# Set-attention neighbour aggregation for a graph network, with layer normalization

A Trainium2 kernel in raw Bass, and a series of changes to it. Each change is traced through the code, then its result is given.

The DVE first locates each node's edge range: a sampling loop over `ITS` tiles counts into `count1`, and a second loop refines the result in `windows` that the Pool queue gathers in two halves. The main part then runs as a software pipeline over `OCTETS` octets of nodes, in which `steps` issues straight steps up to `LOOP_FROM`, a loop of eight steps per group, and a straight tail up to `END`. In each step Pool gathers rows into one of the eight slots of `gathered`, PE transposes and multiplies into the PSUM banks `B_QH` to `B_SEED`, ScalarE copies and exponentiates, and the DVE forms masks, softmax statistics and residuals. Each stage works on the octet that lies its lag `L_...` behind the newest one, and `has`, `has_batch` and `has_iteration` decide whether that octet exists and, for the last two, whether it opens a batch or an iteration. Its hand-overs, between engines and from one DVE instruction to the next, are ordered by semaphores whose counts are computed from the octet, batch, iteration or round.

## The inputs

The reference program's inputs, by name, type and shape:

~~~text
x: float32 [12500, 64]
src: int32 [400000]
dst: int32 [400000]
L0_gnn_w_lin: float32 [64, 64]
L0_gnn_b_lin: float32 [64]
L0_gnn_enc_in_w: float32 [64, 192]
L0_gnn_enc_in_b: float32 [192]
L0_gnn_enc_out_w: float32 [64, 64]
L0_gnn_enc_out_b: float32 [64]
L0_gnn_enc_ff_w: float32 [64, 64]
L0_gnn_enc_ff_b: float32 [64]
L0_gnn_pma_lin_w: float32 [64, 64]
L0_gnn_pma_lin_b: float32 [64]
L0_gnn_pma_seed: float32 [1, 64]
L0_gnn_pma_in_w: float32 [64, 192]
L0_gnn_pma_in_b: float32 [192]
L0_gnn_pma_out_w: float32 [64, 64]
L0_gnn_pma_out_b: float32 [64]
L0_gnn_pma_ff_w: float32 [64, 64]
L0_gnn_pma_ff_b: float32 [64]
L0_gnn_dec_in_w: float32 [64, 192]
L0_gnn_dec_in_b: float32 [192]
L0_gnn_dec_out_w: float32 [64, 64]
L0_gnn_dec_out_b: float32 [64]
L0_gnn_dec_ff_w: float32 [64, 64]
L0_gnn_dec_ff_b: float32 [64]
~~~

## The kernel

This version passes the check below. Parts that the changes do not touch are left out, as marked.

~~~python
from contextlib import ExitStack
import concourse.bass as bass
from concourse import mybir
ALU = mybir.AluOpType
ACT = mybir.ActivationFunctionType
F32 = mybir.dt.float32
I32 = mybir.dt.int32
BF16 = mybir.dt.bfloat16
AX_X = mybir.AxisListType.X
P = 128
D = 64
DEG = 32
QUADS = P // DEG
OCT = 8
PAIRS = OCT // 2
OCTS_PER_IT = P // (QUADS * OCT)
TILES_PER_IT = OCT * OCTS_PER_IT
RING = 8
ROW = 4 * D
MASKED = -3.0e38
FLT_MAX = 3.4028234663852886e38
EPS = 1e-5
SAMPLES = 625
HALF = 7
CHUNK = 7
L_SCORES = 1
L_MASK = 2
L_SOFTMAX = 3
L_NORM = 4
L_ATTEND = 5
L_FF = 6
L_PMA = 7
L_BACK = 8
L_SEED = 12
L_SEED_T = 13
L_WEIGHTS = 14
L_POOL = 15
L_DEC1 = 16
L_DEC2 = 17
L_OUT = 18
class Step:
    def __init__(self, group, at, octets):
        self.group, self.at, self.looped, self.octets = group, at, not isinstance(group, int), octets
    def octet(self, lag):
        return self.group * 8 + (self.at - lag)
    def batch(self, lag):
        return self.group * 4 + (self.at - lag) // 2
    def iteration(self, lag):
        return self.group * 2 + (self.at - lag) // 4
    def round(self, lag):
        return self.group + (self.at - lag) // RING
    def slot(self, lag, n):
        return (self.at - lag) % n
    def has(self, lag):
        return self.looped or 0 <= self.at - lag < self.octets
    def has_batch(self, lag):
        return (self.at - lag) % 2 == 0 and (self.looped or 0 <= self.at - lag < self.octets)
    def has_iteration(self, lag):
        return (self.at - lag) % 4 == 0 and (self.looped or 0 <= self.at - lag < self.octets)
def wait(eng, sem, count):
    if isinstance(count, int) and count <= 0:
        return
    eng.wait_ge(sem, count)
def wait_apart(eng, sem, count, passed):
    if isinstance(count, int) and count <= 0:
        return
    eng.wait_ge(sem, count)
    if not isinstance(count, int):
        eng.sem_inc(passed, 1)
def gnn_kernel(nc, a, out):
    x, src, dst = a["x"], a["src"], a["dst"]
    w = {k[len("L0_gnn_"):]: v for k, v in a.items() if k.startswith("L0_gnn_")}
    N, E = x.shape[0], src.shape[0]
    ITS = -(-N // P)
    NPAD = ITS * P
    LAST = N - (ITS - 1) * P
    OCTETS = ITS * OCTS_PER_IT
    WINDOW = E // SAMPLES
    CHUNKS = ITS // CHUNK
    BLOCK = E // 125
    assert x.shape[1] == D and SAMPLES * WINDOW == E and ITS % (2 * HALF) == 0 and ITS % (2 * CHUNK) == 0
    assert BLOCK % WINDOW == 0 and 125 * BLOCK == E
    PER_ROW = BLOCK // WINDOW
    LOOP_FROM = L_OUT + 2
    GROUPS = (OCTETS - LOOP_FROM) // RING
    LOOP_TO = LOOP_FROM + RING * GROUPS
    END = OCTETS + L_OUT
    with ExitStack() as ctx:
        def sb(name, shape, dt=F32):
            return ctx.enter_context(nc.sbuf_tensor(name, shape, dt))
        def sem(name):
            return ctx.enter_context(nc.semaphore(name))
        table = nc.dram_tensor("node_table", (NPAD, ROW), F32).ap()
        dst_rows = nc.dram_tensor("dst_rows", (SAMPLES, WINDOW), F32).ap()
        dst_samples = nc.dram_tensor("dst_samples", (1, SAMPLES), F32).ap()
        src_padded = nc.dram_tensor("src_padded", (E + D, 1), I32).ap()
        gathered = sb("gathered", [P, RING, OCT * ROW])
        probs_diag = sb("probs_diag", [P, 2, 2 * OCT, P])
        qT = sb("qT", [P, 2, 512])
# ... lines 100 to 105 left out
        empty = sb("empty", [P, 512])
        scores = sb("scores", [P, 512])
        probs = sb("probs", [P, 2, 512])
        top = sb("top", [P, 16])
        total = sb("total", [P, 16])
        share = sb("share", [P, 16])
# ... lines 112 to 116 left out
        empty2 = sb("empty2", [P, P])
        scores2 = sb("scores2", [P, P])
        top2 = sb("top2", [P, QUADS])
        total2 = sb("total2", [P, QUADS])
# ... lines 121 to 133 left out
        ident = sb("ident", [P, P])
        shift = scores[:, P:3 * P].rearrange("p (a b) -> p a b", a=2)
        seed_perm = empty[:, :].rearrange("p (a b) -> p a b", a=QUADS)
        pool_perm = scores[:, 0:P]
        quad_of = sb("quad_of", [P, QUADS])
        tile_of = sb("tile_of", [P, OCT])
# ... lines 140 to 159 left out
        COLS = ["b_lin", "ff_b", "pma_b", "seed", "bq2", "bk2", "bv2", "bo2", "bff2", "bv3", "bo3", "bff3",
                "qs", "b1", "b3", "c2"]
        col = {n: i for i, n in enumerate(COLS)}
        def c_(n, rows_=D):
            return cols[0:rows_, col[n]:col[n] + 1]
# ... lines 165 to 190 left out
        ps = ctx.enter_context(nc.psum_tensor("ps", [P, 8, 512], F32))
        B_QH, B_KX, B_S, B_AV, B_FF, B_POOL, B_SEED = 0, 1, 2, 4, 5, 6, 7
# ... lines 193 to 258 left out
        def steps(eng, body):
            for t in range(LOOP_FROM):
                body(Step(0, t, OCTETS))
            with eng.Fori(0, GROUPS) as group:
                for k in range(RING):
                    body(Step(group, LOOP_FROM + k, OCTETS))
            for t in range(LOOP_TO, END + 1):
                body(Step(0, t, OCTETS))
        WEIGHT_LOADS = []
        def vec(name, lo=0, hi=D):
            return w[name][lo:hi].rearrange("(n o) -> n o", o=1)
        def load(dst_ap, src_ap):
            WEIGHT_LOADS.append((dst_ap, src_ap))
# ... lines 272 to 296 left out
        DIAG_LOADS = [(ff_diag[0:D, 0:D], w["enc_ff_w"]), (ff_diag[D:P, D:P], w["enc_ff_w"]),
                      (pma_diag[0:D, 0:D], w["pma_lin_w"]), (pma_diag[D:P, D:P], w["pma_lin_w"])]
        ALL_WEIGHTS = 16 * (len(WEIGHT_LOADS) + len(DIAG_LOADS))
        @block.sync
        def _(sp):
# ... lines 302 to 311 left out
            sp.wait_ge(dst_out, 16)
            sp.dma_start(sample_f, dst_samples.broadcast_to((P, SAMPLES))).then_inc(samples_in, 16)
            sp.dma_start(dst_rows.rearrange("(p n) m -> p (n m)", p=125), dst_f).then_inc(dst_out, 16)
            sp.wait_ge(dve_zero, 1)
            for d_, s_ in DIAG_LOADS:
                sp.dma_start(d_, s_).then_inc(w_in, 16)
            def load_chunk(c, b):
                sp.dma_start(xin[:, b], x[bass.ds(c * (CHUNK * P), CHUNK * P), :].rearrange(
                    "(t p) d -> p t d", p=P)).then_inc(x_in[b], 16)
            def store_chunk(c, b):
                sp.dma_start(table[bass.ds(c * (CHUNK * P), CHUNK * P), :].rearrange("(t p) n -> p t n", p=P),
                             trow[:, b].rearrange("p (t n) -> p t n", t=CHUNK)).then_inc(tab_out[b], 16)
# ... lines 324 to 368 left out
        ROWS_LOADED = 16 * (QUADS + sum(1 for q in range(QUADS) if LAST > q * DEG))
# ... lines 370 to 376 left out
            def one_where_zero(view, pattern, base, mult=1):
                nc.gpsimd.affine_select(out=view, in_=view, compare_op=ALU.not_equal, fill=1.0, base=base,
                                        pattern=pattern, channel_multiplier=mult).then_inc(pool_cst, 1)
# ... lines 380 to 387 left out
            def gather_windows(table_ap, size, index, ready, target, landed):
                with pool.Fori(0, ITS // (2 * HALF)) as g:
                    for h in range(2):
                        wait_apart(pool, ready, g * 2 + (h + 1), pool_passed)
                        for t in range(HALF):
                            pool.indirect_dma_start(
                                out=target[:, h, t, 0:size], out_offset=None, in_=table_ap,
                                in_offset=bass.IndirectOffsetOnAxis(ap=index[:, h, t:t + 1], axis=0),
                            ).then_inc(landed[h], 16)
# ... lines 397 to 403 left out
            def step(s):
                if not s.has(0):
                    return
                wait_apart(pool, av_ps, s.octet(RING - 1), pool_passed)
                wait_apart(pool, idx_ready, s.octet(-1), pool_passed)
                for t in range(OCT):
                    pool.indirect_dma_start(
                        out=gathered[:, s.slot(0, RING), t * ROW:(t + 1) * ROW], out_offset=None, in_=table,
                        in_offset=bass.IndirectOffsetOnAxis(ap=idx[:, s.slot(0, RING), t:t + 1], axis=0),
                    ).then_inc(g_in[s.slot(0, RING)], 16)
            steps(pool, step)
        @block.tensor
        def _(pe):
# ... lines 417 to 463 left out
            def turn(s, c, bank):
                for p in range(PAIRS):
                    lo = 2 * p * ROW + c
                    mm = pe.transpose(ps[:, bank, p * P:(p + 1) * P],
                                      gathered[:, s.slot(0, RING), lo:lo + 2 * ROW - 3:4], ident[:, :])
                return mm
            def step(s):
                if s.has(0):
                    wait(pe, h_sb, s.octet(0))
                    pe.wait_ge(g_in[s.slot(0, RING)], s.round(0) * (16 * OCT) + 16 * OCT)
                    turn(s, 0, B_QH).then_inc(q_ps, 1)
                    wait(pe, back_sb, s.octet(L_BACK))
                    turn(s, 1, B_KX).then_inc(k_ps, 1)
                if s.has(L_PMA):
                    wait(pe, xb_sb, s.octet(L_PMA - 1))
                    pe.matmul(ps[:, B_FF, :], pma_diag[:, :], xb[:, s.slot(L_PMA, 2), :], start=True, stop=True
                              ).then_inc(pma_ps, 1)
                if s.has_iteration(L_POOL):
                    wait(pe, weights2_ok, s.iteration(L_POOL) + 1)
                    wait(pe, y_ok, s.iteration(L_POOL))
                    wait(pe, back_sb, s.octet(L_POOL - OCTS_PER_IT))
                    for c in range(OCTS_PER_IT):
                        mm = pe.matmul(ps[DEG * c:DEG * c + DEG, B_POOL, :],
                                       weights2[:, c].rearrange("p t a -> p (t a)"),
                                       xp_rows[:, (s.slot(L_POOL, RING) + c) % RING, :], start=True, stop=True)
                    mm.then_inc(pool_ps, 1)
                if s.has(L_ATTEND):
                    if s.slot(L_ATTEND, 2) == 0:
                        wait(pe, p_diag, s.batch(L_ATTEND) * 4 + 4)
                    wait(pe, h2_sb, s.octet(L_ATTEND))
                    for p in range(PAIRS):
# ... lines 495 to 501 left out
                    mm.then_inc(av_ps, 1)
                if s.has(L_SCORES):
                    if s.slot(L_SCORES, 2) == 0:
                        wait(pe, s_sb, s.batch(L_SCORES))
                    wait(pe, k_sb, s.octet(L_SCORES - 1))
                if s.has(0):
                    wait(pe, q_sb, s.octet(-1))
                    turn(s, 2, B_QH).then_inc(h_ps, 1)
                if s.has(L_SCORES):
                    par = s.slot(L_SCORES, 2)
                    for p in range(PAIRS):
# ... lines 513 to 520 left out
                    mm.then_inc(s_ps, 1)
                if s.has_iteration(L_DEC1):
                    fin_op(s, L_DEC1, 1, pooledT_ok, ps_fin[0:D, :], mats["wvo2"], pooledT)
                if s.has_iteration(L_DEC2):
                    fin_op(s, L_DEC2, 3, pvec_ok, ps_fin[0:D, :], mats["wvo3"], pvec)
                if s.has_iteration(L_OUT):
                    if s.has_iteration(L_WEIGHTS):
                        wait(pe, weights2_ok, s.iteration(L_WEIGHTS) + 1)
                    wait_apart(pe, decr_ok, s.iteration(L_OUT) + 1, pe_passed)
                    pe.transpose(ps_fin[:, 0:D], decr[:, :], ident[0:D, 0:D]).then_inc(fin_ps, 1)
                if s.has(L_FF):
                    wait(pe, xp_sb, s.octet(L_FF))
                    wait(pe, h2_sb, s.octet(L_FF - 1))
                    pe.matmul(ps[:, B_FF, :], ff_diag[:, :], h2[:, s.slot(L_FF, 2), :], start=True, stop=True
                              ).then_inc(ff_ps, 1)
                if s.has(L_BACK):
                    if s.has(0):
                        wait(pe, k_sb, s.octet(-1))
                    else:
                        wait(pe, back_sb, s.octet(L_BACK))
                    wait(pe, xp_sb, s.octet(L_BACK - 1))
                    for p in range(PAIRS):
                        mm = pe.transpose(ps[:, B_KX, p * P:(p + 1) * P],
                                          xp[:, s.slot(L_BACK, 2), p * P:(p + 1) * P], ident[:, :])
                    mm.then_inc(back_ps, 1)
                    c = s.slot(L_BACK, OCTS_PER_IT)
                    if c == 0:
                        wait(pe, s2_sb, s.iteration(L_BACK))
                    for p in range(PAIRS):
                        mm = pe.matmul(ps_seed[DEG * c:DEG * c + DEG, :], seed_u[:, 6 - 2 * p:38 - 2 * p],
                                       xp[:, s.slot(L_BACK, 2), p * P:(p + 1) * P],
                                       start=(p == 0), stop=(p == PAIRS - 1))
                    mm.then_inc(seed_ps, 1)
                if s.has_iteration(L_POOL):
                    wait_apart(pe, pooled_ok, s.iteration(L_POOL) + 1, pe_passed)
                    pe.transpose(ps_fin[0:D, :], pooled[:, :], ident[:, :]).then_inc(fin_ps, 1)
                if s.has_iteration(L_DEC1):
                    fin_op(s, L_DEC1, 2, hid1_ok, ps_fin[0:D, :], mats["p_ff"], hid1)
                if s.has_iteration(L_DEC2):
                    fin_op(s, L_DEC2, 4, hid2_ok, ps_fin[0:D, :], mats["d_ff"], hid2)
                if s.has_iteration(L_SEED_T):
                    wait(pe, p2_norm, s.iteration(L_SEED_T) + 1)
                    pe.transpose(ps_seedT, scores2[:, :], ident[:, :]).then_inc(seedT_ps, 1)
            def fin_op(s, lag, n, ready, out_, lhs, rhs):
                wait_apart(pe, ready, s.iteration(lag) + 1, pe_passed)
                pe.matmul(out_, lhs[:, :], rhs[:, :], start=True, stop=True).then_inc(fin_ps, 1)
            steps(pe, step)
        @block.scalar
        def _(act):
            def copy(o, i):
                return nc.scalar.activation(o, i, ACT.Copy)
            act.wait_ge(dst_in, 16)
            copy(sample_own[:, :], dst_i[:, 0:BLOCK:WINDOW]).then_inc(dst_cast, 1)
            copy(dst_f, dst_i).then_inc(dst_cast, 1)
            act.wait_ge(w_in, ALL_WEIGHTS)
            act.wait_ge(dve_zero, 1)
            def table_chunk(g, b):
                n = g * 2 + (b + 1)
                act.wait_ge(t_xT, n)
                copy(xinT, ps_xT).then_inc(t_xTc, 1)
                act.wait_ge(t_node, n)
                nc.scalar.activation(nodeT[0:D, :], ps_node, ACT.Identity, bias=c_("b_lin")).then_inc(t_nodec, 1)
                act.wait_ge(t_row, n)
                wait(act, tab_out[b], g * 16)
                copy(trow[:, b, :], ps_row).then_inc(t_rowc, 1)
            table_chunk(0, 0)
            table_chunk(0, 1)
            with act.Fori(1, CHUNKS // 2) as g:
                table_chunk(g, 0)
                table_chunk(g, 1)
            def step(s):
                if s.has(0):
                    act.wait_ge(q_ps, s.octet(-1))
                    wait(act, s_ps, s.octet(1))
                    copy(qT[:, s.slot(0, 2), :], ps[:, B_QH, :]).then_inc(q_sb, 1)
                    act.wait_ge(k_ps, s.octet(-1))
                    copy(kT[:, s.slot(0, 2), :], ps[:, B_KX, :]).then_inc(k_sb, 1)
                if s.has_iteration(L_SEED_T):
                    wait(act, s2_diff, s.iteration(L_SEED_T) + 1)
                    nc.scalar.activation(scores2[:, :], scores2[:, :], ACT.Exp).then_inc(p2_exp, 1)
                if s.has(L_PMA):
                    act.wait_ge(pma_ps, s.octet(L_PMA - 1))
                    wait(act, seed_ps, s.octet(L_PMA + 1))
                    nc.scalar.activation(xp[:, s.slot(L_PMA, 2), :], ps[:, B_FF, :], ACT.Relu,
                                         bias=c_("pma_b", P)).then_inc(xp_sb, 1)
                if s.has(0):
                    act.wait_ge(h_ps, s.octet(-1))
                    wait(act, h2_sb, s.octet(RING - 1))
                    copy(hT[:, s.slot(0, RING), :], ps[:, B_QH, :]).then_inc(h_sb, 1)
                if s.has_batch(L_SOFTMAX):
                    wait(act, s_diff, s.batch(L_SOFTMAX) + 1)
                    wait(act, p_diag, s.batch(L_SOFTMAX + 2) * 4)
                    nc.scalar.activation(probs[:, s.slot(L_SOFTMAX, 4) // 2, :], scores[:, :], ACT.Exp
                                         ).then_inc(p_exp, 1)
                if s.has_iteration(L_DEC1):
                    wait(act, fin_ps, s.iteration(L_DEC1) * 6 + 1)
                    copy(pooledT[:, :], ps_fin[0:D, :]).then_inc(pooledT_ok, 1)
                    wait(act, fin_ps, s.iteration(L_DEC1) * 6 + 2)
                    nc.scalar.activation(hid1[:, :], ps_fin[0:D, :], ACT.Identity, bias=c_("b1")).then_inc(hid1_ok, 1)
                if s.has_iteration(L_DEC2):
                    wait(act, fin_ps, s.iteration(L_DEC2) * 6 + 4)
                    nc.scalar.activation(hid2[:, :], ps_fin[0:D, :], ACT.Identity, bias=c_("b3")).then_inc(hid2_ok, 1)
                if s.has(L_BACK):
                    act.wait_ge(back_ps, s.octet(L_BACK - 1))
                    wait(act, pool_ps, s.iteration(L_BACK) - 1)
                    copy(xp_rows[:, s.slot(L_BACK, RING), :], ps[:, B_KX, :]).then_inc(back_sb, 1)
            steps(act, step)
            act.wait_ge(ln_ok, 5)
            nc.scalar.activation(lnv[:, 3, :], lnv[:, 2, :], ACT.Sqrt, bias=eps[:, 0:1], scale=1.0).then_inc(ln_std, 1)
        @block.vector
        def _(dve):
            V = nc.vector
            chained = [0]
            def link(ins):
                chained[0] += 1
                ins.then_inc(dve_chain, 1)
                dve.wait_ge(dve_chain, chained[0])
# ... lines 638 to 642 left out
            V.memset(seed_u[:, :], 0.0)
            V.memset(row_i[:, :], 0)
            V.memset(start_i[:, :], 0)
            V.memset(idx_all[:, ITS * DEG:], 0)
            V.memset(starts[:, ITS:ITS + 1], float(E))
            V.memset(eps[:, :], EPS)
            V.memset(rows[:, ITS - 1, :], 0.0).then_inc(dve_zero, 1)
            dve.wait_ge(pool_cst, 2)
            V.tensor_copy(iota_j[:, :], iota_ji[:, :])
            link(V.tensor_copy(node_f[:, :], node_i[:, :]))
            dve.wait_ge(samples_in, 16)
            with dve.Fori(0, ITS) as m:
                V.tensor_scalar(junk[:, 0:SAMPLES], sample_f, node_f[:, bass.ds(m, 1)], None, ALU.is_lt, ALU.add,
                                accum_out=count1[:, bass.ds(m, 1)]).then_inc(sampled, 1)
                dve.wait_ge(sampled, m + 1)
            link(V.tensor_scalar(row_f[:, :], count1[:, :], -1.0, 0.0, ALU.add, ALU.max))
            link(V.tensor_copy(row_i[:, 0:ITS], row_f[:, :]))
            V.tensor_copy(win_idx[:, :, :], row_i[:, 0:2 * HALF].rearrange("p (h t) -> p h t", h=2)
                          ).then_inc(win_idx_ready, 2)
            marked = [0]
            def mark(ins):
                marked[0] += 1
                ins.then_inc(prep, 1)
                dve.wait_ge(prep, marked[0])
            dve.wait_ge(w_in, ALL_WEIGHTS)
            dve.wait_ge(pool_cst, 2 + 3 + 2 * QUADS)
            V.tensor_reduce(quad_of[:, :], ident[:, :].rearrange("p (a j) -> p a j", j=DEG), AX_X, ALU.add)
            V.tensor_reduce(tile_of[:, :], ident[:, :].rearrange("p (c t a) -> p t c a", c=QUADS, t=OCT),
                            mybir.AxisListType.XY, ALU.add)
# ... lines 672 to 682 left out
            mark(V.tensor_scalar(c_("qs"), ps[0:D, 3, 0:1], c_("bq2"), D ** -0.5,
                                 ALU.add, ALU.mult))
            mark(V.tensor_copy(wide[:, :], c_("qs").broadcast_to((D, P))))
            dve.wait_ge(prep_pe, 10)
            V.tensor_copy(seed_u[0:D, 6:7], ps[0:D, 4, 0:1])
# ... lines 688 to 693 left out
            mark(V.tensor_copy(wide[:, D:2 * D], ps[0:D, 1, 0:D]))
            for t, n in ((ff_diag, P), (mats["p_ff"], D), (mats["d_ff"], D)):
                V.tensor_tensor(t[:, :], t[:, :], ident[0:n, 0:n], ALU.add)
            dve.wait_ge(prep_pe, 12)
            V.tensor_copy(mats["wvo2"][:, :], ps[0:D, 6, 0:D])
            mark(V.tensor_tensor(mats["wvo3"][:, :], ps[0:D, 7, 0:D], ident[0:D, 0:D], ALU.add))
            link(V.memset(borrowed, 0.0))
            with dve.Fori(0, ITS // (2 * HALF)) as g:
                for h in range(2):
                    dve.wait_ge(win_in[h], g * (16 * HALF) + 16 * HALF)
                    for t in range(HALF):
                        m = g * (2 * HALF) + (h * HALF + t)
                        V.tensor_scalar(junk[:, 0:WINDOW], windows[:, h, t, :], node_f[:, bass.ds(m, 1)], None,
                                        ALU.is_lt, ALU.add, accum_out=below[:, bass.ds(m, 1)]).then_inc(searched, 1)
                        dve.wait_ge(searched, m + 1)
                    V.tensor_copy(win_idx[:, h, :], row_i[:, bass.ds(g * (2 * HALF) + (h + 2) * HALF, HALF)]
                                  ).then_inc(win_idx_ready, 1)
            link(V.scalar_tensor_tensor(starts[:, 0:ITS], row_f[:, :], float(WINDOW), below[:, :], ALU.mult, ALU.add))
            link(V.tensor_copy(start_i[:, 0:ITS], starts[:, 0:ITS]))
            V.tensor_copy(sidx[:, :, :], start_i[:, 0:2 * HALF].rearrange("p (h t) -> p h t", h=2)
                          ).then_inc(sidx_ready, 2)
            dve.wait_ge(shifted, 1)
            V.tensor_tensor(counts[:, :], ps[:, 0, 0:ITS], starts[:, 0:ITS], ALU.subtract).then_inc(counted, 1)
            dve.wait_ge(counted, 1)
            link(V.tensor_scalar(counts_b[:, :], counts[:, :], float(DEG), None, ALU.min))
            V.transpose(count_slot[:, :].rearrange("p (m b) -> p m b", b=DEG),
                        counts_b[:, :].unsqueeze(2).broadcast_to((P, ITS, DEG)))
            dve.wait_ge(permuted, 1)
            for q in range(QUADS):
                V.tensor_copy(count_seed[:, :, q], ps[:, 1, q * P:q * P + ITS])
            link(V.tensor_scalar(nonempty[:, :], ps[:, 2, 0:ITS], 0.0, None, ALU.is_gt))
            with dve.Fori(0, ITS // (2 * HALF)) as g:
                for h in range(2):
                    dve.wait_ge(swin_in[h], g * (16 * HALF) + 16 * HALF)
                    V.tensor_copy(src_all[:, bass.ds(g * (2 * HALF * DEG) + h * HALF * DEG, HALF * DEG)],
                                  src_win[:, h].rearrange("p t n -> p (t n)")).then_inc(src_copied, 1)
                    V.tensor_copy(sidx[:, h, :], start_i[:, bass.ds(g * (2 * HALF) + (h + 2) * HALF, HALF)]
                                  ).then_inc(sidx_ready, 1)
            dve.wait_ge(src_copied, ITS // HALF)
            link(V.transpose(idx_all[:, 0:ITS * DEG], src_all))
            V.tensor_copy(idx[:, :, :].rearrange("p s t -> p (s t)"), idx_all[:, 0:RING * OCT]
                          ).then_inc(idx_ready, RING)
            def by_slot(ap):
                return ap.rearrange("p (t j) -> p t j", j=DEG)
            iota_slots = iota_j[:, :].unsqueeze(1).broadcast_to((P, 2, DEG))
            def step(s):
                if s.has_batch(L_SOFTMAX):
                    n = s.batch(L_SOFTMAX)
                    dve.wait_ge(s_ps, s.octet(L_SOFTMAX - 2))
                    dve.wait_ge(mask_ok, n + 1)
                    wait(dve, p_exp, n)
                    V.scalar_tensor_tensor(scores[:, :].rearrange("p (h n) -> p h n", h=2),
                                           empty[:, :].rearrange("p (h n) -> p h n", h=2), MASKED, ps_scores,
                                           ALU.mult, ALU.add).then_inc(s_sb, 1)
                if s.has_iteration(L_DEC2):
                    m = s.iteration(L_DEC2)
                    wait(dve, fin_ps, m * 6 + 3)
                    V.scalar_tensor_tensor(pvec[:, :], ps_fin[0:D, :], c_("bff2"), hid1[:, :], ALU.add, ALU.max
                                           ).then_inc(pvec_ok, 1)
                if s.has_batch(L_SOFTMAX):
                    n = s.batch(L_SOFTMAX)
                    dve.wait_ge(s_sb, n + 1)
                    V.tensor_reduce(top[:, :], by_slot(scores[:, :]), AX_X, ALU.max).then_inc(s_top, 1)
                if s.has_batch(L_NORM):
                    pr = probs[:, s.slot(L_NORM, 4) // 2, :]
                    n = s.batch(L_NORM)
                    dve.wait_ge(p_exp, n + 1)
                    V.tensor_reduce(total[:, :], by_slot(pr), AX_X, ALU.add).then_inc(p_sum, 1)
                if s.has(L_ATTEND):
                    wait(dve, av_ps, s.octet(L_ATTEND - 1))
                    wait(dve, h_sb, s.octet(L_ATTEND - 1))
                    wait(dve, ff_ps, s.octet(L_ATTEND + 1))
                    V.tensor_tensor(h2[:, s.slot(L_ATTEND, 2), :], ps[:, B_AV, :],
                                    hT[:, s.slot(L_ATTEND, RING), :], ALU.add).then_inc(h2_sb, 1)
                if s.has_batch(L_SOFTMAX):
                    dve.wait_ge(s_top, n + 1)
                    V.tensor_tensor(by_slot(scores[:, :]), by_slot(scores[:, :]),
                                    top[:, :].unsqueeze(2).broadcast_to((P, 16, DEG)), ALU.subtract
                                    ).then_inc(s_diff, 1)
                if s.has_batch(L_NORM):
                    dve.wait_ge(p_sum, n + 1)
                    V.reciprocal(share[:, :], total[:, :]).then_inc(p_share, 1)
                if s.has_iteration(L_OUT):
                    out_rows(s)
                if s.has_iteration(L_WEIGHTS):
                    wait(dve, seedT_ps, s.iteration(L_WEIGHTS) + 1)
                    wait(dve, pool_ps, s.iteration(L_WEIGHTS))
                    V.tensor_tensor(
                        weights2[:, :, :, :],
                        ps_seedT.rearrange("p (c t) -> p c t", c=OCTS_PER_IT)[:, :, 0:OCT].unsqueeze(3).broadcast_to(
                            (P, OCTS_PER_IT, OCT, QUADS)),
                        quad_of[:, :].unsqueeze(1).unsqueeze(1).broadcast_to((P, OCTS_PER_IT, OCT, QUADS)),
                        ALU.mult).then_inc(weights2_ok, 1)
                if s.has_batch(L_NORM):
                    dve.wait_ge(p_share, n + 1)
                    V.tensor_tensor(by_slot(pr), by_slot(pr), share[:, :].unsqueeze(2).broadcast_to((P, 16, DEG)),
                                    ALU.mult).then_inc(p_norm, 1)
                if s.has(L_FF):
                    wait(dve, ff_ps, s.octet(L_FF - 1))
                    wait(dve, pma_ps, s.octet(L_FF + 1))
                    V.scalar_tensor_tensor(xb[:, s.slot(L_FF, 2), :], ps[:, B_FF, :], c_("ff_b", P),
                                           h2[:, s.slot(L_FF, 2), :], ALU.add, ALU.max).then_inc(xb_sb, 1)
                if s.has_batch(L_NORM):
                    dve.wait_ge(p_norm, n + 1)
                    wait(dve, av_ps, s.octet(L_NORM + 2))
                    for q in range(QUADS):
                        lo = DEG * q
                        V.transpose(probs_diag[lo:lo + DEG, s.slot(L_NORM, 4) // 2, :, lo:lo + DEG],
                                    pr[lo:lo + DEG, :].rearrange("p (t j) -> p t j", j=DEG)).then_inc(p_diag, 1)
                if s.has_iteration(L_SEED):
                    m = s.iteration(L_SEED)
                    V.tensor_tensor(empty2[:, :].rearrange("p (a j) -> p a j", j=DEG),
                                    iota_j[:, :].unsqueeze(1).broadcast_to((P, QUADS, DEG)),
                                    count_seed[:, bass.ds(m, 1), :].rearrange("p m a -> p (m a)").unsqueeze(2)
                                    .broadcast_to((P, QUADS, DEG)), ALU.is_ge).then_inc(m2_cmp, 1)
                    dve.wait_ge(m2_cmp, m + 1)
                    V.tensor_scalar(empty2[:, :], empty2[:, :], MASKED, None, ALU.mult).then_inc(m2_ok, 1)
                if s.has_iteration(L_SEED):
                    dve.wait_ge(m2_ok, m + 1)
                    dve.wait_ge(seed_ps, s.octet(L_SEED - 4))
                    wait(dve, seedT_ps, m)
                    V.scalar_tensor_tensor(scores2[:, :], ps_seed, c_("c2", P), empty2[:, :], ALU.add, ALU.add
                                           ).then_inc(s2_sb, 1)
                    dve.wait_ge(s2_sb, m + 1)
                    V.tensor_reduce(top2[:, :], by_slot(scores2[:, :]), AX_X, ALU.max).then_inc(s2_top, 1)
                    dve.wait_ge(s2_top, m + 1)
                    V.tensor_tensor(by_slot(scores2[:, :]), by_slot(scores2[:, :]),
                                    top2[:, :].unsqueeze(2).broadcast_to((P, QUADS, DEG)), ALU.subtract
                                    ).then_inc(s2_diff, 1)
                if s.has_iteration(L_SEED_T):
                    m = s.iteration(L_SEED_T)
                    dve.wait_ge(p2_exp, m + 1)
                    V.tensor_reduce(total2[:, :], by_slot(scores2[:, :]), AX_X, ALU.add).then_inc(p2_sum, 1)
                    dve.wait_ge(p2_sum, m + 1)
                    V.reciprocal(share2[:, :], total2[:, :]).then_inc(p2_share, 1)
                    dve.wait_ge(p2_share, m + 1)
                    V.tensor_tensor(by_slot(scores2[:, :]), by_slot(scores2[:, :]),
                                    share2[:, :].unsqueeze(2).broadcast_to((P, QUADS, DEG)), ALU.mult
                                    ).then_inc(p2_norm, 1)
                if s.has_iteration(L_POOL):
                    m = s.iteration(L_POOL)
                    dve.wait_ge(pool_ps, m + 1)
                    V.tensor_tensor(pool_part[:, :].rearrange("p (t d) -> p t d", d=D),
                                    ps[:, B_POOL, :].rearrange("p (t d) -> p t d", d=D),
                                    tile_of[:, :].unsqueeze(2).broadcast_to((P, OCT, D)), ALU.mult
                                    ).then_inc(pool_own, 1)
                    dve.wait_ge(pool_own, m + 1)
                    wait(dve, fin_ps, m * 6 - 5 if s.looped or m > 0 else 0)
                    V.tensor_reduce(pooled[:, :], pool_part[:, :].rearrange("p (t d) -> p d t", d=D), AX_X, ALU.add
                                    ).then_inc(pooled_ok, 1)
                if s.has_iteration(L_OUT):
                    y_rows(s)
                if s.has(0):
                    if s.looped or 1 <= s.at <= OCTETS - RING:
                        dve.wait_ge(g_in[s.slot(1, RING)], s.round(1) * (16 * OCT) + 16 * OCT)
                        V.tensor_copy(idx[:, s.slot(1, RING), :], idx_all[:, bass.ds(s.octet(1 - RING) * OCT, OCT)]
                                      ).then_inc(idx_ready, 1)
                if s.has_batch(L_MASK):
                    n = s.batch(L_MASK)
                    V.tensor_tensor(
                        empty[:, :].rearrange("p (h t j) -> p h t j", h=2, j=DEG),
                        iota_j[:, :].unsqueeze(1).unsqueeze(1).broadcast_to((P, 2, OCT, DEG)),
                        count_slot[:, bass.ds(n * 16, 16)].rearrange("p (t h) -> p h t", h=2).unsqueeze(3).broadcast_to(
                            (P, 2, OCT, DEG)), ALU.is_ge).then_inc(mask_ok, 1)
            def out_rows(s):
                m = s.iteration(L_OUT)
                if s.has_iteration(L_WEIGHTS):
                    dve.wait_ge(seedT_ps, s.iteration(L_WEIGHTS) + 1)
                dve.wait_ge(fin_ps, m * 6 + 5)
                V.scalar_tensor_tensor(dec[:, :], ps_fin[0:D, :], c_("bff3"), hid2[:, :], ALU.add, ALU.max
                                       ).then_inc(dec_ok, 1)
                dve.wait_ge(dec_ok, m + 1)
                V.tensor_scalar(decr[:, :], dec[:, :], 0.0, FLT_MAX, ALU.max, ALU.min).then_inc(decr_ok, 1)
            def y_rows(s):
                m = s.iteration(L_OUT)
                dve.wait_ge(fin_ps, m * 6 + 6)
                row = rows[:, bass.ds(m, 1), :].rearrange("p m d -> p (m d)")
                V.scalar_tensor_tensor(row, ps_fin[:, 0:D], nonempty[:, bass.ds(m, 1)], row, ALU.mult, ALU.add
                                       ).then_inc(y_ok, 1)
                dve.wait_ge(y_ok, m + 1)
                V.bn_stats(stats[:, bass.ds(m, 1), :].rearrange("p m n -> p (m n)"), row).then_inc(stats_ok, 1)
# ... lines 875 to 878 left out
            V.tensor_tensor(mean, stats[:, :, 1], stats[:, :, 4], ALU.add).then_inc(ln_ok, 1)
            V.tensor_tensor(half, stats[:, :, 1], stats[:, :, 4], ALU.subtract).then_inc(ln_ok, 1)
            V.tensor_tensor(var, stats[:, :, 2], stats[:, :, 5], ALU.add).then_inc(ln_ok, 1)
            dve.wait_ge(ln_ok, 3)
# ... lines 883 to 896 left out
_OUT = (12500, 64)
def kernel(**inputs):
# ... lines 899 to 903 left out
    for name, value in inputs.items():
        arr = np.ascontiguousarray(value)
        arrays[f"in_{name}"] = arr
        args[name] = nc.dram_tensor(f"in_{name}", arr.shape, mybir.dt.from_np(arr.dtype), kind="ExternalInput").ap()
    out = nc.dram_tensor("out_rows", _OUT, F32, kind="ExternalOutput").ap()
# ... lines 909 to 912 left out
~~~

## The check

Each version is built for the chip and then run in the instruction-level simulator with its race detector on. The run must end, and the outputs must be finite and agree with the reference within bounds. A version can fail by a data race (a PSUM bank conflict among them), a semaphore race, a deadlock, NaN or inf, wrong values, a read of memory that it has not written, or a refusal by the build. The simulator fills memory that was never written with NaN and refuses most reads of bytes that still belong to an earlier tile.

## Change 1, to the kernel above

~~~diff
--- before.py
+++ after.py
@@ -534,10 +534,7 @@
                     pe.matmul(ps[:, B_FF, :], ff_diag[:, :], h2[:, s.slot(L_FF, 2), :], start=True, stop=True
                               ).then_inc(ff_ps, 1)
                 if s.has(L_BACK):
-                    if s.has(0):
-                        wait(pe, k_sb, s.octet(-1))
-                    else:
-                        wait(pe, back_sb, s.octet(L_BACK))
+                    wait(pe, k_sb, s.octet(-1) if s.has(0) else OCTETS)
                     wait(pe, xp_sb, s.octet(L_BACK - 1))
                     for p in range(PAIRS):
                         mm = pe.transpose(ps[:, B_KX, p * P:(p + 1) * P],
@@ -595,9 +592,6 @@
                     copy(qT[:, s.slot(0, 2), :], ps[:, B_QH, :]).then_inc(q_sb, 1)
                     act.wait_ge(k_ps, s.octet(-1))
                     copy(kT[:, s.slot(0, 2), :], ps[:, B_KX, :]).then_inc(k_sb, 1)
-                if s.has_iteration(L_SEED_T):
-                    wait(act, s2_diff, s.iteration(L_SEED_T) + 1)
-                    nc.scalar.activation(scores2[:, :], scores2[:, :], ACT.Exp).then_inc(p2_exp, 1)
                 if s.has(L_PMA):
                     act.wait_ge(pma_ps, s.octet(L_PMA - 1))
                     wait(act, seed_ps, s.octet(L_PMA + 1))
@@ -612,6 +606,9 @@
                     wait(act, p_diag, s.batch(L_SOFTMAX + 2) * 4)
                     nc.scalar.activation(probs[:, s.slot(L_SOFTMAX, 4) // 2, :], scores[:, :], ACT.Exp
                                          ).then_inc(p_exp, 1)
+                if s.has_iteration(L_SEED):
+                    wait(act, s2_diff, s.iteration(L_SEED) + 1)
+                    nc.scalar.activation(scores2[:, :], scores2[:, :], ACT.Exp).then_inc(p2_exp, 1)
                 if s.has_iteration(L_DEC1):
                     wait(act, fin_ps, s.iteration(L_DEC1) * 6 + 1)
                     copy(pooledT[:, :], ps_fin[0:D, :]).then_inc(pooledT_ok, 1)
@@ -652,9 +649,10 @@
             link(V.tensor_copy(node_f[:, :], node_i[:, :]))
             dve.wait_ge(samples_in, 16)
             with dve.Fori(0, ITS) as m:
+                dve.wait_ge(sampled, m)
                 V.tensor_scalar(junk[:, 0:SAMPLES], sample_f, node_f[:, bass.ds(m, 1)], None, ALU.is_lt, ALU.add,
                                 accum_out=count1[:, bass.ds(m, 1)]).then_inc(sampled, 1)
-                dve.wait_ge(sampled, m + 1)
+            dve.wait_ge(sampled, ITS)
             link(V.tensor_scalar(row_f[:, :], count1[:, :], -1.0, 0.0, ALU.add, ALU.max))
             link(V.tensor_copy(row_i[:, 0:ITS], row_f[:, :]))
             V.tensor_copy(win_idx[:, :, :], row_i[:, 0:2 * HALF].rearrange("p (h t) -> p h t", h=2)
@@ -703,9 +701,10 @@
                     dve.wait_ge(win_in[h], g * (16 * HALF) + 16 * HALF)
                     for t in range(HALF):
                         m = g * (2 * HALF) + (h * HALF + t)
+                        dve.wait_ge(searched, m)
                         V.tensor_scalar(junk[:, 0:WINDOW], windows[:, h, t, :], node_f[:, bass.ds(m, 1)], None,
                                         ALU.is_lt, ALU.add, accum_out=below[:, bass.ds(m, 1)]).then_inc(searched, 1)
-                        dve.wait_ge(searched, m + 1)
+                    dve.wait_ge(searched, g * (2 * HALF) + (h + 1) * HALF)
                     V.tensor_copy(win_idx[:, h, :], row_i[:, bass.ds(g * (2 * HALF) + (h + 2) * HALF, HALF)]
                                   ).then_inc(win_idx_ready, 1)
             link(V.scalar_tensor_tensor(starts[:, 0:ITS], row_f[:, :], float(WINDOW), below[:, :], ALU.mult, ALU.add))
@@ -765,11 +764,6 @@
                     wait(dve, ff_ps, s.octet(L_ATTEND + 1))
                     V.tensor_tensor(h2[:, s.slot(L_ATTEND, 2), :], ps[:, B_AV, :],
                                     hT[:, s.slot(L_ATTEND, RING), :], ALU.add).then_inc(h2_sb, 1)
-                if s.has_batch(L_SOFTMAX):
-                    dve.wait_ge(s_top, n + 1)
-                    V.tensor_tensor(by_slot(scores[:, :]), by_slot(scores[:, :]),
-                                    top[:, :].unsqueeze(2).broadcast_to((P, 16, DEG)), ALU.subtract
-                                    ).then_inc(s_diff, 1)
                 if s.has_batch(L_NORM):
                     dve.wait_ge(p_sum, n + 1)
                     V.reciprocal(share[:, :], total[:, :]).then_inc(p_share, 1)
@@ -800,6 +794,10 @@
                         lo = DEG * q
                         V.transpose(probs_diag[lo:lo + DEG, s.slot(L_NORM, 4) // 2, :, lo:lo + DEG],
                                     pr[lo:lo + DEG, :].rearrange("p (t j) -> p t j", j=DEG)).then_inc(p_diag, 1)
+                if s.has_batch(L_SOFTMAX):
+                    n = s.batch(L_SOFTMAX)
+                    dve.wait_ge(s_sb, n + 1)
+                    V.tensor_reduce(top[:, :], by_slot(scores[:, :]), AX_X, ALU.max).then_inc(s_top, 1)
                 if s.has_iteration(L_SEED):
                     m = s.iteration(L_SEED)
                     V.tensor_tensor(empty2[:, :].rearrange("p (a j) -> p a j", j=DEG),
@@ -808,6 +806,11 @@
                                     .broadcast_to((P, QUADS, DEG)), ALU.is_ge).then_inc(m2_cmp, 1)
                     dve.wait_ge(m2_cmp, m + 1)
                     V.tensor_scalar(empty2[:, :], empty2[:, :], MASKED, None, ALU.mult).then_inc(m2_ok, 1)
+                if s.has_batch(L_SOFTMAX):
+                    dve.wait_ge(s_top, n + 1)
+                    V.tensor_tensor(by_slot(scores[:, :]), by_slot(scores[:, :]),
+                                    top[:, :].unsqueeze(2).broadcast_to((P, 16, DEG)), ALU.subtract
+                                    ).then_inc(s_diff, 1)
                 if s.has_iteration(L_SEED):
                     dve.wait_ge(m2_ok, m + 1)
                     dve.wait_ge(seed_ps, s.octet(L_SEED - 4))
~~~

The change replaces the tail `back_sb` wait by `k_sb` at `OCTETS`, moves the `scores2` exponential to `L_SEED`, shifts the `sampled` and `searched` waits, adds a later `top` reduction and moves the `scores` subtraction behind it. Two things are to be checked: whether `s_top` reaching `n + 1` covers every write of `top` before that subtraction, and whether each tail `B_KX` overwrite follows the `xp_rows` copy.

The diff adds a second reduction of `scores` into `top` and leaves the first in place. `L_SOFTMAX` batches fall on odd steps; at step 3, batch 0, no other DVE block stands between the two. The second waits only for `s_sb` at 1, which the first had already waited for, and no wait on `s_top` separates them. Nothing orders the second write of `top` behind the first. Both write the same maxima, so that pair alone would not spoil the values. The count would: each batch raises `s_top` by 2, so at batch 1 the subtraction's wait for 2 already holds and nothing orders its read of the new `top`.

In the tail, `k_sb` stays at `OCTETS`, 392. At step 398 `L_FF` is over, and nothing orders the `B_KX` transposes behind step 397's copy into `xp_rows`. A third fault sits at step 16: ScalarE's `scores2` exponential waits for `s2_diff`, behind the DVE's `ff_ps` wait, behind PE's `pooledT_ok` wait, which ScalarE serves only after that exponential. Step 3 comes before both.

Verdict: it fails with a data race.

Result: the version failed with a data race.

~~~text
RaceCondition: Single-core race (core 0)
WRITE(top) without proper synchronization with prior op WRITE(top) which is DVE instruction #299, but this WRITE is only synchronized with DVE instructions through #298.
Prior Instruction I-5039 : DVE TensorReduce wait:S[s_sb]>=1 out=[dt.float32@top_set:[[16, 128], [1, 16]]] in=[dt.float32@scores_set:[[512, 128], [32, 16], [1, 32]]] op=AluOpType.max axis=AxisListType.X  update:S[s_top]++1
Current Instruction I-5041 : DVE TensorReduce wait:S[s_sb]>=1 out=[dt.float32@top_set:[[16, 128], [1, 16]]] in=[dt.float32@scores_set:[[512, 128], [32, 16], [1, 32]]] op=AluOpType.max axis=AxisListType.X  update:S[s_top]++1
~~~

## Change 2, to the kernel above

~~~diff
--- before.py
+++ after.py
@@ -703,9 +703,10 @@
                     dve.wait_ge(win_in[h], g * (16 * HALF) + 16 * HALF)
                     for t in range(HALF):
                         m = g * (2 * HALF) + (h * HALF + t)
+                        dve.wait_ge(searched, m)
                         V.tensor_scalar(junk[:, 0:WINDOW], windows[:, h, t, :], node_f[:, bass.ds(m, 1)], None,
                                         ALU.is_lt, ALU.add, accum_out=below[:, bass.ds(m, 1)]).then_inc(searched, 1)
-                        dve.wait_ge(searched, m + 1)
+                    dve.wait_ge(searched, g * (2 * HALF) + (h + 1) * HALF)
                     V.tensor_copy(win_idx[:, h, :], row_i[:, bass.ds(g * (2 * HALF) + (h + 2) * HALF, HALF)]
                                   ).then_inc(win_idx_ready, 1)
             link(V.scalar_tensor_tensor(starts[:, 0:ITS], row_f[:, :], float(WINDOW), below[:, :], ALU.mult, ALU.add))
~~~

In the window search, the change puts the wait on `searched` before each `V.tensor_scalar`, with count `m`, and adds one wait after the loop over `t`. Two things are to be checked: whether each write of `junk` is ordered behind the previous one, across halves and groups too, and whether the closing count covers all reads of `windows[:, h]` before `win_idx_ready` is raised.

Each `V.tensor_scalar` of the search writes `junk` and adds 1 to `searched`. Its index is `m = g * (2 * HALF) + (h * HALF + t)`; with `HALF` 7 and `ITS` 98 it runs from 0 to 97 without a gap. Operation `m` now waits for `searched` at `m`, and only the `m` operations before it can have raised the semaphore, so the count is met when all of them are complete. At `h` 1, `t` 0 of group 0 the count is 7, and at the start of group 1 it is 14, so halves and groups are joined. Operation 0 waits for 0; the sampling loop closed its own writes of `junk` with `dve.wait_ge(sampled, m + 1)`.

The closing wait asks for `g * (2 * HALF) + (h + 1) * HALF`, which is 7, then 14, and 98 at the end. That includes all seven reads of `windows[:, h]`. The copy that raises `win_idx_ready` stands behind this wait, so its increment follows those reads. The final 98 also covers every column of `below` before `starts` is formed.

Verdict: it passes the check.

Result: the version passed the check.

## Change 3, to the kernel above

~~~diff
--- before.py
+++ after.py
@@ -652,9 +652,10 @@
             link(V.tensor_copy(node_f[:, :], node_i[:, :]))
             dve.wait_ge(samples_in, 16)
             with dve.Fori(0, ITS) as m:
+                dve.wait_ge(sampled, m)
                 V.tensor_scalar(junk[:, 0:SAMPLES], sample_f, node_f[:, bass.ds(m, 1)], None, ALU.is_lt, ALU.add,
                                 accum_out=count1[:, bass.ds(m, 1)]).then_inc(sampled, 1)
-                dve.wait_ge(sampled, m + 1)
+            dve.wait_ge(sampled, ITS)
             link(V.tensor_scalar(row_f[:, :], count1[:, :], -1.0, 0.0, ALU.add, ALU.max))
             link(V.tensor_copy(row_i[:, 0:ITS], row_f[:, :]))
             V.tensor_copy(win_idx[:, :, :], row_i[:, 0:2 * HALF].rearrange("p (h t) -> p h t", h=2)
~~~

In the sampling loop, the change moves the wait on `sampled` ahead of `V.tensor_scalar`, with count `m`, and adds a wait for `ITS` after the loop. Two things are to be checked: whether each iteration's write of `junk` is ordered behind the previous iteration's write, and whether every column of `count1` has landed before the operation that forms `row_f` reads it.

Every iteration of the sampling loop writes `junk[:, 0:SAMPLES]` and one column of `count1`, and adds 1 to `sampled`. `ITS` is 98, and `m` runs from 0 to 97. Before iteration `m` the DVE waits for `sampled` at `m`. Only the earlier iterations raise this semaphore, once each on completion, so the count `m` means that iterations 0 to `m - 1` are complete. Iteration 1 waits for 1, iteration 97 for 97, and iteration 0 passes at 0 with no earlier iteration to follow. Each write of `junk` is therefore ordered behind the one before it.

When the loop ends, the increment of iteration 97 has not been waited for. The Trainium skill (VectorE: DVE Perf Modes) states that the pipeline drain alone does not make a same-engine read after a write safe. `dve.wait_ge(sampled, ITS)` asks for 98, the full number of increments, and stands ahead of the `V.tensor_scalar` that reads `count1[:, :]` into `row_f`. All 98 columns have landed by then, and the last write of `junk` is closed too.

Verdict: it passes the check.

Result: the version passed the check.

## Change 4, on top of change 2

~~~diff
--- before.py
+++ after.py
@@ -534,10 +534,7 @@
                     pe.matmul(ps[:, B_FF, :], ff_diag[:, :], h2[:, s.slot(L_FF, 2), :], start=True, stop=True
                               ).then_inc(ff_ps, 1)
                 if s.has(L_BACK):
-                    if s.has(0):
-                        wait(pe, k_sb, s.octet(-1))
-                    else:
-                        wait(pe, back_sb, s.octet(L_BACK))
+                    wait(pe, k_sb, s.octet(-1) if s.has(0) else OCTETS)
                     wait(pe, xp_sb, s.octet(L_BACK - 1))
                     for p in range(PAIRS):
                         mm = pe.transpose(ps[:, B_KX, p * P:(p + 1) * P],
@@ -652,9 +649,10 @@
             link(V.tensor_copy(node_f[:, :], node_i[:, :]))
             dve.wait_ge(samples_in, 16)
             with dve.Fori(0, ITS) as m:
+                dve.wait_ge(sampled, m)
                 V.tensor_scalar(junk[:, 0:SAMPLES], sample_f, node_f[:, bass.ds(m, 1)], None, ALU.is_lt, ALU.add,
                                 accum_out=count1[:, bass.ds(m, 1)]).then_inc(sampled, 1)
-                dve.wait_ge(sampled, m + 1)
+            dve.wait_ge(sampled, ITS)
             link(V.tensor_scalar(row_f[:, :], count1[:, :], -1.0, 0.0, ALU.add, ALU.max))
             link(V.tensor_copy(row_i[:, 0:ITS], row_f[:, :]))
             V.tensor_copy(win_idx[:, :, :], row_i[:, 0:2 * HALF].rearrange("p (h t) -> p h t", h=2)
~~~

The change makes the `L_BACK` transposes wait on `k_sb` for `OCTETS` in the tail instead of on `back_sb`, and moves the `sampled` wait ahead of each sampling operation, with a wait for `ITS` afterwards. Two things are to be checked: whether every tail overwrite of `B_KX` follows the previous octet's copy into `xp_rows`, and whether all of `count1` lands before `row_f` is formed.

`OCTETS` is 392, and `k_sb` gets its last increment at step 391, so from step 392 the new wait passes at once. PE's other wait on `back_sb` for `s.octet(L_BACK)` stands under `s.has(0)` and is gone as well. Through step 397 `L_FF` still waits for `xp_sb` at `s.octet(L_FF)`, raised by that step's `Relu`, which stands behind the previous copy in ScalarE's FIFO queue.

At step 398 `L_FF` is over. Apart from the spent wait on `k_sb`, the transposes wait for `xp_sb` at 391, raised by step 397's `Relu`; PE's earlier waits of that step, on `xb_sb`, `weights2_ok` and `decr_ok`, lead back to ScalarE work no later than step 397's, ahead of its copy. ScalarE issues the copy of octet 389 from `ps[:, B_KX, :]` after that `Relu`, and nothing makes PE wait for it. PE can overwrite bank 1 while ScalarE reads it; the Trainium skill (PSUM — Partial Sum Buffer) states that such a pair collides in hardware and can spoil the read.

The sampling loop holds: iteration `m` waits for `sampled` at `m`, and `dve.wait_ge(sampled, ITS)` closes all 98 columns of `count1` before `row_f` is formed.

Verdict: it fails with a data race.

Result: the version failed with a data race.

~~~text
PsumBankConflict: PSUM bank conflict (core 0): PE WRITE(ps) and the earlier Activation READ(ps) both use PSUM bank 1, partitions 0-31, and nothing orders them: the earlier instruction is Activation instruction #2582 and engine PE is only synchronized with Activation instructions through #2581. Two engines may not access one 2048-byte PSUM bank within the same 32-partition quadrant at the same time, reads included and whether or not their bytes overlap (here partitions 0-127 on Activation and 0-127 on PE): the bank is one single-ported RAM per partition and the hardware does not arbitrate. On trn2 the NEFF runs to completion and NRT reports TRAINIUM_NC_ERROR_TYPE_PSUM_COLLISION (NRT_EXEC_COMPLETED_WITH_ERR, code 1004), a colliding read can return corrupted data and a colliding Activation or DVE write is mostly dropped; measured for every pairing of a PE write, an Activation read or write and a DVE read or write in one block, clean across quadrants and across banks. Order the two with a semaphore wait, or put them on different banks. (neuron-cc's scheduler fences such pairs, in a pass concourse does not run; Tile serializes the accesses to each PSUM bank.)
[cut]
~~~

## Change 5, on top of change 3

~~~diff
--- before.py
+++ after.py
@@ -704,9 +704,10 @@
                     dve.wait_ge(win_in[h], g * (16 * HALF) + 16 * HALF)
                     for t in range(HALF):
                         m = g * (2 * HALF) + (h * HALF + t)
+                        dve.wait_ge(searched, m)
                         V.tensor_scalar(junk[:, 0:WINDOW], windows[:, h, t, :], node_f[:, bass.ds(m, 1)], None,
                                         ALU.is_lt, ALU.add, accum_out=below[:, bass.ds(m, 1)]).then_inc(searched, 1)
-                        dve.wait_ge(searched, m + 1)
+                    dve.wait_ge(searched, g * (2 * HALF) + (h + 1) * HALF)
                     V.tensor_copy(win_idx[:, h, :], row_i[:, bass.ds(g * (2 * HALF) + (h + 2) * HALF, HALF)]
                                   ).then_inc(win_idx_ready, 1)
             link(V.scalar_tensor_tensor(starts[:, 0:ITS], row_f[:, :], float(WINDOW), below[:, :], ALU.mult, ALU.add))
~~~

In the window search, the change moves the wait on `searched` ahead of each `V.tensor_scalar`, with count `m`, and adds a wait after each half's loop. Two things are to be checked: whether the count `m` orders each write of `junk` behind the one before it, and whether all `HALF` operations on `windows[:, h]` are complete before `win_idx_ready` lets `pool` refill it.

The search operation with index `m` writes `junk[:, 0:WINDOW]` and adds 1 to `searched`; `m` counts from 0 to 97 through seven groups of two halves of seven. Its wait asks for `m`, exactly the number of operations ahead of it, so it passes only when each of them has completed. The first operation of the second half waits for 7, that of group 1 for 14. Operation 0 waits for 0; the sampling loop's last write of `junk` was already closed by `dve.wait_ge(sampled, ITS)`.

After the loop over `t` the DVE waits for `g * (2 * HALF) + (h + 1) * HALF`. In group 0, half 0, that is 7: all `HALF` reads of `windows[:, 0]` are complete. Only then is the copy into `win_idx[:, h, :]` issued, which adds 1 to `win_idx_ready`. The semaphore starts with 2 from the first copy, and Pool waits for `g * 2 + (h + 1)`, so its group 1, half 0 needs 3, the increment of this very copy. No refill reaches a half that is still being read.

Verdict: it passes the check.

Result: the version passed the check.
